# A change to a kernel

A Trainium2 kernel in Tile. Each change is traced through the code before it is run; then its result is given, and at the end why.

## The inputs

From the reference program:

~~~python
kernel_name = 'mk_adj_preln_d1_adj_256_c98efe'
def setup_inputs(seed: int = 0):
    np.random.seed(seed)
    _w = jnp.asarray
    def _rec_inputs():
        import jax
        import jax.numpy as jnp
        _gk = jax.random.key(seed)
        x = 7.22e-05 + 1 * jax.random.normal(jax.random.fold_in(_gk, 1), (32, 512, 256), jnp.float32)
        _w = (1.0 + jnp.arange(512, dtype=jnp.float32)) ** -0.5
        _w = _w / _w.mean()
        _pij = jnp.clip(0.0625 * _w[:, None] * _w[None, :], 0.0, 1.0)
        _a = jax.random.uniform(jax.random.fold_in(_gk, 2), (32, 512, 512)) < _pij
        _a = jnp.logical_or(_a, jnp.swapaxes(_a, -1, -2))
        _a = jnp.logical_or(_a, jnp.eye(512, dtype=bool))
        _af = _a.astype(jnp.float32)
        adj = _af
        return x, adj
    x, adj = _rec_inputs()
    def _L0_gnn_setup():
        import jax, jax.numpy as jnp
        import numpy as np
        from jax import lax
        DIM = 256
        EPS = 1e-05
        def _bn(h, g, b, m, v):
            scale = g / jnp.sqrt(v + EPS)
            return h * scale[None, :, None] + (b - m * scale)[None, :, None]
        def _conv1d(h, w, pad):
            return lax.conv_general_dilated(h, w, window_strides=(1,), padding=[(pad, pad)], dimension_numbers=('NCH', 'OIH', 'NCH'))
        key = jax.random.key(seed)
        ks = jax.random.split(key, 16)
        bs, n, d = (16, 2048, DIM)
        s = 0.05
        return {'x': jax.random.normal(ks[0], (bs, n, d), jnp.float32), 'mask': jnp.ones((bs, n, n), jnp.float32), 'w_se': jax.random.normal(ks[1], (3, d), jnp.float32) * s, 'b_se': jnp.zeros((3,), jnp.float32), 'conv1_w': jax.random.normal(ks[2], (d, d, 1), jnp.float32) * s, 'bn1_g': jnp.ones((d,), jnp.float32), 'bn1_b': jnp.zeros((d,), jnp.float32), 'bn1_m': jnp.zeros((d,), jnp.float32), 'bn1_v': jnp.ones((d,), jnp.float32), 'conv2_w': jax.random.normal(ks[3], (d, d, 17), jnp.float32) * s, 'bn2_g': jnp.ones((d,), jnp.float32), 'bn2_b': jnp.zeros((d,), jnp.float32), 'bn2_m': jnp.zeros((d,), jnp.float32), 'bn2_v': jnp.ones((d,), jnp.float32), 'w_msg': jax.random.normal(ks[4], (d, d), jnp.float32) * s, 'b_msg': jnp.zeros((d,), jnp.float32), 'w_ih': jax.random.normal(ks[5], (3 * d, 2 * d), jnp.float32) * s, 'b_ih': jnp.zeros((3 * d,), jnp.float32), 'w_hh': jax.random.normal(ks[6], (3 * d, d), jnp.float32) * s, 'b_hh': jnp.zeros((3 * d,), jnp.float32)}
    _L0_gnn_all = _L0_gnn_setup()
    _L0_gnn_in = {k: v for k, v in _L0_gnn_all.items() if k in ('w_se', 'b_se', 'conv1_w', 'bn1_g', 'bn1_b', 'bn1_m', 'bn1_v', 'conv2_w', 'bn2_g', 'bn2_b', 'bn2_m', 'bn2_v', 'w_msg', 'b_msg', 'w_ih', 'b_ih', 'w_hh', 'b_hh', )}
    del _L0_gnn_all
    return {
        "x": x,
        "adj": adj,
        "L0_gnn_w_se": _L0_gnn_in["w_se"],
        "L0_gnn_b_se": _L0_gnn_in["b_se"],
        "L0_gnn_conv1_w": _L0_gnn_in["conv1_w"],
        "L0_gnn_bn1_g": _L0_gnn_in["bn1_g"],
        "L0_gnn_bn1_b": _L0_gnn_in["bn1_b"],
        "L0_gnn_bn1_m": _L0_gnn_in["bn1_m"],
        "L0_gnn_bn1_v": _L0_gnn_in["bn1_v"],
        "L0_gnn_conv2_w": _L0_gnn_in["conv2_w"],
        "L0_gnn_bn2_g": _L0_gnn_in["bn2_g"],
        "L0_gnn_bn2_b": _L0_gnn_in["bn2_b"],
        "L0_gnn_bn2_m": _L0_gnn_in["bn2_m"],
        "L0_gnn_bn2_v": _L0_gnn_in["bn2_v"],
        "L0_gnn_w_msg": _L0_gnn_in["w_msg"],
        "L0_gnn_b_msg": _L0_gnn_in["b_msg"],
        "L0_gnn_w_ih": _L0_gnn_in["w_ih"],
        "L0_gnn_b_ih": _L0_gnn_in["b_ih"],
        "L0_gnn_w_hh": _L0_gnn_in["w_hh"],
        "L0_gnn_b_hh": _L0_gnn_in["b_hh"],
    }
~~~

## The kernel

This version passes the check below. Parts that the changes do not touch are left out, as marked.

~~~python
from contextlib import ExitStack
import concourse.bass as bass
import concourse.tile as tile
from concourse import mybir
from concourse.masks import make_identity
from concourse._compat import with_exitstack
F32 = mybir.dt.float32
AF = mybir.ActivationFunctionType
ALU = mybir.AluOpType
PSUM = bass.MemoryType.PSUM
P = 128
EPS = 1e-5
# ... lines 13 to 24 left out
from itertools import islice
G = 4
U = 29
Q = 18
STARTS = (0, 116, 252, 388, 523, 658, 793, 928)
NG = len(STARTS) - 1
UG = max(j - i for i, j in zip(STARTS, STARTS[1:]))
PER = (STARTS[-1] - STARTS[1]) / (NG - 1) / U
# ... lines 33 to 38 stand in the diff
def kernel_body(
    ctx: ExitStack,
    tc: tile.TileContext,
    x: bass.AP,
    adj: bass.AP,
# ... lines 44 to 50 left out
    w_ih: bass.AP,
    w_hh: bass.AP,
    out: bass.AP,
):
    nc = tc.nc
    B, N, D = x.shape
    NT = N // P
    ND = D // P
# ... lines 59 to 62 left out
    const = ctx.enter_context(tc.tile_pool(name="const", bufs=1))
    front = ctx.enter_context(tc.tile_pool(name="front", bufs=2))
    cv = ctx.enter_context(tc.tile_pool(name="cv", bufs=1))
    dram = ctx.enter_context(tc.tile_pool(name="dram", bufs=1, space=bass.MemoryType.DRAM))
    acc = ctx.enter_context(tc.tile_pool(name="acc", bufs=3, space=PSUM))
# ... lines 68 to 71 left out
    late = None
    now = 5.0
    LAG = 0.6
# ... lines 75 to 91 left out
    def matmul(ps, lhsT, rhs, **more):
        nonlocal now
        now += max(0.223, 0.005 + elements(ps) / 600.0)
        nc.tensor.matmul(ps, lhsT, rhs, **more)
# ... lines 96 to 100 left out
        for _ in range(n):
# ... lines 102 to 108 left out
    def later(t, f):
        LATER.append((t, f))
        LATER.sort(key=lambda e: e[0])
    def settle():
        while LATER:
            LATER.pop(0)[1]()
# ... lines 115 to 125 left out
    XS, HT, HB, HR, HR_AT, HG, XN, XR = {}, {}, {}, {}, {}, {}, {}, {}
# ... lines 127 to 133 left out
    def fetch(b, xs=None):
        XS[b] = front.tile([P, NT, D], F32, name="x_sb", bufs=2) if xs is None else xs
        step = NT // 2 if b == 0 else NT
# ... lines 137 to 148 left out
            HR[b] = front.tile([P, ND, N], F32, name="hT", bufs=2)
            nc.sync.dma_start(HR[b], HD[b])
            HR_AT[b] = now + 8.0
    def load_graph(b):
        if b < B and b not in HG and begun > b:
            settle_stores()
            HG[b] = front.tile([P, ND, N], F32, name="hTg", bufs=1)
            nc.sync.dma_start(HG[b], HD[b])
    def load_gates(b):
        if b >= B or b in HB:
            return
        settle_stores()
        HB[b] = late.tile([P, ND, N], F32, name="hTb", bufs=2)
        nc.sync.dma_start(HB[b], HD[b])
        HB_AT[b] = now + 8.0
    def load_conv(b):
        if b < B and b not in XC and evacuated.get(b, 1e9) <= now:
            XC[b] = late.tile([P, ND, N], F32, name="xconv", bufs=2)
            nc.sync.dma_start(XC[b], CD[b])
            XC_AT[b] = now + 7.0
    def residual(b):
        if b not in XC or b in RES or now < max(XC_AT.get(b, 1e9), HB_AT.get(b, 1e9)):
            return
        dve.tensor_tensor(XC[b], XC[b], HB[b], op=ALU.add)
        RES[b] = 1e9
        def relu():
            act.activation(XC[b], XC[b], AF.Relu)
            RES[b] = act.free + LAG
        later(dve.free + 0.3, relu)
    def load_sums(b, d):
        if b < B and (b, d) not in XN:
# ... lines 180 to 185 stand in the diff
    nc.sync.dma_start(vec, vecs)
    w1 = const.tile([P, ND, D], F32)
    nc.sync.dma_start(w1, conv1_w)
    prep_ctx = ExitStack()
    prep = prep_ctx.enter_context(tc.tile_pool(name="prep", bufs=1))
    wraw = prep.tile([P, ND, 2, 3, 3, D], F32)
    nc.gpsimd.memset(wraw[:, :, 0, 0, 0, :], 0.0)
    wflat = wraw.rearrange("p i a b c o -> p i (a b c) o")
    wmsg = const.tile([P, ND, D + 3], F32)
    bmsg = const.tile([P, D + 3], F32)
# ... lines 196 to 199 left out
    def rsqrt(dst, var):
        n = dst.shape[-1]
        t = front.tile([P, 4], F32, name="veps")
        dve.tensor_scalar(t[:, :n], var, EPS, None, op0=ALU.add)
        nc.gpsimd.tensor_tensor(dst, t[:, :n], mhalf[:, :n], op=ALU.pow)
    def bn_affine(name):
        g, bb, m, v = (vec[:, _COL[f"{name}_{k}"] : _COL[f"{name}_{k}"] + ND] for k in "gbmv")
        sc = const.tile([P, ND], F32, name=f"{name}_scale")
        sh = const.tile([P, ND], F32, name=f"{name}_shift")
        rs = front.tile([P, ND], F32, name="bn_rs")
        rsqrt(rs, v)
        dve.tensor_tensor(sc, g, rs, op=ALU.mult)
        t = front.tile([P, ND], F32, name="bn_t")
        dve.tensor_tensor(t, m, sc, op=ALU.mult)
        dve.tensor_tensor(sh, bb, t, op=ALU.subtract)
        return sc, sh
    h1 = const.tile([P, Q * RV], F32)
    def input_of(g):
        return h1[:, : Q * sizes(g)[3]].rearrange("p (q i v) -> p q i v", q=Q, i=ND)
    def zeros(g):
        at = input_of(g)
        for b in range(B + 1):
            v = U * b - STARTS[g]
            if 0 <= v <= sizes(g)[0]:
                nc.gpsimd.memset(at[:, : Q if v == sizes(g)[0] else LEAD, :, v : v + 1], 0.0)
                if v > 0:
                    nc.gpsimd.memset(at[:, Q - 1 : Q, :, v - 1 : v], 0.0)
    zeros(0)
    class Graphs:
        def __init__(self):
            self.masks, self.asked = {}, 0
            self.aug = front.tile([P, NT, 5], F32, name="aug", bufs=1)
            self.augr = front.tile([P, NT, 4, 32], F32, name="augr", bufs=1)
            self.augl = front.tile([P, NT, 32], F32, name="augl", bufs=1)
# ... lines 234 to 236 left out
            self.left = front.tile([P, P], F32, name="left", bufs=1)
            self.right = front.tile([P, N], F32, name="right", bufs=1)
        def ask(self, more):
            for k in range(self.asked, min(self.asked + more, NT * B)):
                b, c = k // NT, k % NT
                m = self.masks[b, c] = front.tile([P, N], F32, name="m_sb", bufs=4)
# ... lines 243 to 245 left out
                for g in range(P // 32 if b >= TURNED else 0):
                    at = c * P + 32 * g
# ... lines 248 to 253 left out
    def norm(b):
# ... lines 255 to 259 left out
        step = NT // 2 if b == 0 else NT
# ... lines 261 to 291 left out
            HT[b] = front.tile([P, ND, N], F32, name="hT", bufs=2)
        ps = bank()
# ... lines 294 to 299 left out
    def conv1(g, b, o):
        hT = HT[b] if g == 0 else HR[b]
        v0, at = U * b - STARTS[g], input_of(g)
        first, last = max(0, -v0), min(U, sizes(g)[0] - v0)
        n0 = Q * first - LEAD if first else 0
        n1 = Q * last + LEAD if last < U else N
        ps = bank()
# ... lines 307 to 311 left out
        parts = [
# ... lines 313 to 326 left out
    def fives(src, n, rv, new, again=None):
        flat = src.rearrange("p q e -> p (q e)")
        def get(k, some=n):
            return src[:, k : k + 3 * some - 2 : 3, :]
        def sub(dst, a, b):
            some = n if a < 3 else n - 1
            dve.tensor_tensor(dst[:, :some, :], get(a, some), get(b, some), op=ALU.subtract)
            if a > 2:
                at = [src[:, 3 * n - 3 + b, :], flat[:, (b - 3) * rv + 1 : (b - 2) * rv + 1]]
                dve.tensor_tensor(
                    dst[:, some, :], flat[:, (a - 3) * rv + 1 : (a - 2) * rv + 1], at[b > 2],
                    op=ALU.subtract,
                )
        def less2(dst, a, b):
            dve.scalar_tensor_tensor(dst, a, -2.0, b, op0=ALU.mult, op1=ALU.add)
        d1 = new()
        sub(d1, 3, 1)
        yield d1
        t = new()
        sub(t, 2, 0)
        yield None
        less2(t, t, d1)
        yield t
        if not again:
            t = new()
        sub(t, 4, 2)
        yield None
        less2(t, d1, t)
        yield t
        f2 = new()
        sub(f2, 3, 2)
        yield None
        t = new()
        sub(t, 2, 1)
        yield None
        less2(t, t, f2)
        yield t
        less2(f2, get(1), f2)
        yield f2
    def phases(name, n, rv, bufs):
        t = cv.tile([P, n * RV], F32, name=name, bufs=bufs)
        return t[:, : n * rv].rearrange("p (q e) -> p q e", e=rv)
    def operands(g):
        rv = sizes(g)[3]
        h = h1[:, : Q * rv].rearrange("p (q e) -> p q e", q=Q)
# ... lines 372 to 378 stand in the diff
        d02 = bass.AP(d0.tensor, d0.offset, [d0.ap[0], (1, 2), (1, rv)])
        dve.tensor_tensor(
            xd, d02, x2[:, 1:2, :].to_broadcast([P, 2, rv]), op=ALU.subtract
        )
        return xd
    WD = [dram.tile([P, 3, ND, D], F32, name=f"wd{n}") for n in range(25)]
    def taps_of(get, new, inplace):
        t = new()
        dve.scalar_tensor_tensor(t, get(1), 2.0, get(0), op0=ALU.mult, op1=ALU.add)
        dve.scalar_tensor_tensor(t, get(2), 4.0, t, op0=ALU.mult, op1=ALU.add)
        yield t
        yield get(0)
        yield get(2)
        t = new()
        dve.tensor_tensor(t, get(0), get(1), op=ALU.subtract)
        dve.tensor_tensor(t, t, get(2), op=ALU.add)
        yield t
        s = t if inplace else new()
# ... lines 397 to 403 stand in the diff
        taken += 1
        return cv.tile([P, ND, D], F32, name="w", bufs=RING)
    def weights_first():
        outer = [
            taps_of(
                lambda k, i=i: wraw[:, i, :, :, k, :],
                lambda i=i: prep.tile([P, 2, 3, D], F32, name=f"g{i}", bufs=1),
# ... lines 411 to 414 left out
        for j1 in ORDER:
            g = []
            for o in outer:
                g.append(next(o))
                yield 0.0
            inner = [
                taps_of(
                    lambda k, i=i: g[i][:, :, k, :],
                    lambda i=i: prep.tile([P, 2, D], F32, name=f"gg{i}", bufs=2),
# ... lines 424 to 477 left out
    def summed(g):
        nonlocal read
        y = None
        _, nh, nz, _ = sizes(g)
        def columns(name, **more):
            return cv.tile([P, NZ], F32, name=name, **more)[:, :nz]
        def add(dst, a, b, op=ALU.add):
            SUMS.append((sums_at, lambda: dve.tensor_tensor(dst, a, b, op=op)))
# ... lines 486 to 504 left out
        for j1 in ORDER:
# ... lines 506 to 525 left out
            add(n2, n1, n2, ALU.subtract)
            more(n1, n1, 2.0, n2, ALU.subtract)
            add(zends, zends, n1[:, None, :].to_broadcast([P, 2, nz]))
            more(z[:, 1, :], n3, 2.0, n2)
            read = summed_to + len(SUMS)
            if j1 == 3:
                def first(z=z):
                    nonlocal y
                    y = cv.tile([P, 9 * NZ], F32, name="y")[:, : 9 * nz].rearrange("p (e f n) -> p e f n", e=3, f=3)
                    for f in range(3):
                        later(dve.free + 0.1, lambda f=f: act.activation(
                            y[:, :, f], z, AF.Copy, scale=float(1 << f)
                        ))
                SUMS.append((None, first))
            elif j1 in (0, 4):
                onto(j1 // 2, z)
            else:
                for f in range(3):
                    onto(f, z, ALU.subtract if (f, j1) == (1, 2) else ALU.add)
        SUMS.append((sums_at, lambda: EVAC.extend(
            (dve.free + 0.3, y, g, b, o) for b in batches(g) for o in range(ND)
        )))
        yield
    EVAC, PARTS = [], []
    def batches(g):
# ... lines 551 to 557 stand in the diff
        v0 = U * b - STARTS[g]
        first, last = max(0, -v0), min(U, nu - v0)
        c = o * nu + v0 + first
        ys = y.rearrange("p e f (h n) -> p (e f) h n", h=2)
        if g == 0 and b < 2:
            if o == 0:
                XC[b] = late.tile([P, ND, N], F32, name="xconv", bufs=2)
            full = N // Q
            for dst, src in (
                (XC[b][:, o, : Q * full].rearrange("p (u h k) -> p k h u", h=2, k=9), ys[:, :, :, c : c + full]),
                (XC[b][:, o, Q * full :], ys[:, : N - Q * full, 0, c + full]),
            ):
                act.activation(
                    dst, src, AF.Identity, bias=bn2_sh[:, o : o + 1], scale=bn2_sc[:, o : o + 1]
                )
# ... lines 573 to 579 stand in the diff
            AF.Identity, bias=bn2_sh[:, o : o + 1], scale=bn2_sc[:, o : o + 1],
        )
        act.free += 0.7
        PARTS.append(act.free + 5.0)
        n0, n1 = Q * first, min(Q * last, N)
        later(act.free + 0.4, lambda: nc.gpsimd.dma_start(CD[b][:, o, n0:n1], part[:, : n1 - n0]))
# ... lines 586 to 593 stand in the diff
    wide = in_product = exp_waits = False
    pair = None
    freed, made, made_at, bank_at = -1, 0, 0.0, 0.0
    def all_operands():
        for g in range(NG):
            yield from operands(g)
    xs = all_operands()
    def operand_some():
        nonlocal freed
        if len(X2) >= min(at_product + 1 + AHEAD, 25 * NG) or len(X2) >= 25 * made:
# ... lines 604 to 607 left out
        if got is not None:
            X2.append(got)
            X_AT.append(dve.free + LAG)
            if len(X2) % 25 == 21:
                freed = len(X2) // 25
        return True
# ... lines 614 to 620 stand in the diff
    def convolution():
        nonlocal at_product, cps, wide, in_product, pair
        def product(ps, *terms, clear=(True, True)):
            for o in range(ND):
                pairs = [
                    (w[k][:, i, o * P : (o + 1) * P], t[:, at + i * (nu + 1) : at + i * (nu + 1) + nu])
                    for k, t, at in terms
                    for i in range(ND)
                ]
                for n, (lhsT, rhs) in enumerate(pairs):
                    matmul(
                        ps[:, o * nu : (o + 1) * nu], lhsT, rhs,
                        start=(n == 0 and clear[o]), stop=(n == len(pairs) - 1),
                        skip_group_check=True,
                    )
        done = None
        def hand():
            nonlocal done, in_product
            in_product = False
            if done is not None:
                got, done = done, None
                sums.send(got)
        for g in range(NG):
            sums = summed(g)
            next(sums)
            nu, nh, nz, rv = sizes(g)
# ... lines 647 to 652 left out
            for n in range(25):
                at_product = m = 25 * g + n
# ... lines 655 to 675 left out
                w, x2 = WS[m], X2[m]
                if g == 0:
                    ps = cps.tile([P, N], F32, name="ps_c")[:, :nz]
                    d0, d1, d2 = (x2[:, 0, :], 0), (x2[:, 1, :], 0), (x2[:, 0, :], 1)
# ... lines 680 to 683 left out
                else:
                    in_product = True
                    ps = [bank_[:, :nh] for bank_ in pair]
                    if n == LONE:
                        for k in range(2):
                            product(ps[k], (1, x2[:, 1 - k, :], k), clear=(True, False))
                    else:
                        product(ps[0], (2, x2[:, 1, :], 0), clear=(True, False))
                        act.activation(ps[1], ps[0], AF.Copy)
                        yield act.free + LAG
                        load_weights(W_BASE[m] + 1)
                        for k in range(2):
                            product(ps[k], (k, XD[m][:, k, :], 0), clear=(False, False))
                        del XD[m]
                WS[m] = X2[m] = None
                done = ps if g > 0 else [ps]
                if g > 0:
                    later(now + 0.3, hand)
                at_product = m + 1
                yield now
                if g > 0:
# ... lines 705 to 718 stand in the diff
        dve.tensor_tensor(msg[:, c, :], ps[:, :D], bmsg[:, :D], op=ALU.add)
        dve.tensor_tensor(gr.aug[:, c, :3], ps[:, D:], bmsg[:, D:], op=ALU.add)
        if c % 2:
            m = msg[:, c - 1 : c + 1, :]
            later(dve.free + 0.3, lambda: act.activation(m, m, AF.Relu))
    def factors():
        aug, augl = gr.aug, gr.augl
        sq = front.tile([P, NT, 3], F32, name="sq")
        dve.tensor_tensor(sq, aug[:, :, :3], aug[:, :, :3], op=ALU.mult)
        dve.tensor_reduce(aug[:, :, 4:5], sq, axis=mybir.AxisListType.X, op=ALU.add)
        dve.tensor_scalar(augl[:, :, :3], aug[:, :, :3], 2.0, None, op0=ALU.mult)
        dve.tensor_scalar(augl[:, :, 3:4], aug[:, :, 4:5], -1.0, None, op0=ALU.mult)
        dve.tensor_copy(
            gr.augr[:, :, :, :5], aug[:, :, None, :].to_broadcast([P, NT, 4, 5])
        )
    def factors_t():
        settle_stores()
        ps = bank()
        turn(ps[:, :P], gr.augl.rearrange("p c k -> p (c k)"))
        act.activation(gr.left, ps[:, :P], AF.Copy)
        ps = bank()
        for c in range(NT):
            turn(ps[:, c * P : (c + 1) * P], gr.augr[:, c].rearrange("p r k -> p (r k)"))
        act.activation(gr.right, ps, AF.Copy)
    def kernel_exp(at):
        nonlocal now, bank_at, exp_waits
        exp_waits = False
        if not wide:
            extra = acc.tile([P, N], F32, name="ps_acc")
# ... lines 748 to 750 left out
        for c in range(NT):
            k = slice(32 * c, 32 * c + 5)
# ... lines 753 to 759 left out
    def masked(b, at, c):
        if (b, c) not in gr.masks:
            gr.ask(NT * b + c + 1 - gr.asked)
        if b < TURNED:
            m, ps = gr.masks.pop((b, c)), bank()
            for k in range(NT):
                turn(ps[:, k * P : (k + 1) * P], m[:, k * P : (k + 1) * P])
            part = at[:, :, c * P : (c + 1) * P]
            dve.tensor_tensor(part, ps.rearrange("p (k n) -> p k n", k=NT), part, op=ALU.mult)
            later(now + 1.0, lambda: gr.ask(1))
            return
        dve.transpose(gr.right, gr.masks.pop((b, c)))
        if c > 0:
            gr.ask(1)
        dve.tensor_tensor(at[:, c, :], gr.right, at[:, c, :], op=ALU.mult)
    def gather(b, msg, at, d):
        ps = bank()
        matmul_sum(ps, [(msg[:, c, d * P : (d + 1) * P], at[:, c, :]) for c in range(NT)])
        sums = gr.right if d == 0 else at[:, 0, :]
        act.activation(sums, ps, AF.Copy)
# ... lines 780 to 782 left out
    def blocks(t, rows, o):
        for g in range(P // 32):
            at = o * P + 32 * g
            nc.sync.dma_start(
                t[32 * g : 32 * g + 32, :].rearrange("i (k j) -> i k j", j=32),
                rows[:, :, at : at + 32],
# ... lines 789 to 795 stand in the diff
        if b >= TURNED:
            yield lambda: b not in NORMS
            yield NORM_AT[b]
            xs = XS.pop(b)
            nc.gpsimd.dma_start(XD_[b].rearrange("(c p) d -> p c d", p=P), xs)
# ... lines 801 to 806 left out
            HT[b] = front.tile([P, ND, N], F32, name="hT", bufs=2)
# ... lines 808 to 815 left out
            if b + 2 < B:
                later(now + 2.0, lambda: load(b + 2))
# ... lines 818 to 838 left out
    def graph(b):
        nonlocal told, exp_waits
# ... lines 841 to 844 left out
        elif b not in HG:
# ... lines 846 to 848 left out
        for c in range(NT):
# ... lines 850 to 853 left out
        yield dve.free + LAG
        load_graph(b + 1)
        factors_t()
        yield act.free + LAG
        settle_stores()
        at = front.tile([P, NT, N], F32, name="at", bufs=1)
# ... lines 860 to 863 left out
        kernel_exp(at)
        yield act.free + 0.3
        for n in range(NT):
            masked(b, at, n)
            if n < NT - 1:
                yield dve.free - 0.2
        settle()
        yield dve.free + LAG
        for d in range(ND):
            gather(b, msg, at, d)
            if d == 0 and b >= TURNED:
# ... lines 875 to 889 stand in the diff
        x_in = []
        def cols(o, g):
            return slice(g * D + o * P, g * D + (o + 1) * P)
        def products(ps, o, g, ks, then=None, of=None, clear=True):
            sources = ((whh, 0), (wih, 0), (wih, ND))
            of = of or ks
            for k in ks:
                w, at = sources[k]
                for i in range(ND):
                    matmul(
                        ps, w[:, at + i, cols(o, g)], hT[:, i, :] if k == 0 else x_in[2 * k - 2 + i],
                        start=(clear and k == of[0] and i == 0), stop=(k == of[-1] and i == ND - 1),
                        skip_group_check=True,
                    )
                if k == ks[-1] and then is not None:
                    then()
                if k == 2 and o == ND - 1 and g == 2:
                    for d in range(ND):
# ... lines 908 to 913 stand in the diff
            )
            later(act.free + 0.3, lambda: mix_last(r, z, o, s))
        def mix_last(r, z, o, s):
            if is_last(o):
                y = XR[b, o]
                dve.tensor_tensor(z[:, s], z[:, s], r[:, s], op=ALU.mult)
                dve.transpose(r[:, s], z[:, s])
# ... lines 921 to 932 stand in the diff
            return b == B - 1 and o == ND - 1
# ... lines 934 to 940 stand in the diff
            dve.scalar_tensor_tensor(y, turned, 0.5, y, op0=ALU.mult, op1=ALU.add)
        def store(y, o, s):
            for g in range(P // 32):
                at = slice(32 * g, 32 * g + 32)
                dst = OB[b][:, s.start // 32 : s.stop // 32, o * P + 32 * g : o * P + 32 * g + 32]
                src = y[at, s].rearrange("i (k j) -> i k j", j=32)
                if is_last(o):
# ... lines 948 to 961 stand in the diff
                    ps_h[:, s], ps_h[:, s], AF.Identity, bias=bn[:, o : o + 1], scale=0.5
                )
            halves = []
            hidden_at = 0.0
            def reset_hidden():
                nonlocal hidden_at
                while halves:
                    ps, s = halves.pop(0)
                    dve.scalar_tensor_tensor(
                        ps[:, s], r[:, s], 1.0, ps[:, s], op0=ALU.add, op1=ALU.mult
                    )
                    hidden_at = dve.free + 0.3
            def reset_later(ps_h, s=slice(0, N)):
                halves.append((ps_h, s))
# ... lines 976 to 1017 stand in the diff
                reset_hidden()
                yield hidden_at
# ... lines 1020 to 1026 stand in the diff
                    matmul(
                        ps[:, s], wih[:, j, cols(o, 2)], x_in[j][:, s],
                        start=False, stop=(j == 2 * ND - 1), skip_group_check=True,
                    )
# ... lines 1031 to 1036 stand in the diff
            return False
        if EVAC if SUMS[0][0] is None else SUMS[0][0] > max(now, dve.free) + 0.1:
            return False
        sum_all(summed_to + 1)
        return True
# ... lines 1042 to 1046 left out
    def background():
        nonlocal turn_of
        if norm_ahead():
            return True
        near = at_product + 2
        first = [(len(WS), prepare_some), (len(X2), operand_some)]
        for n, some in sorted(first, key=lambda e: e[0]):
# ... lines 1054 to 1057 left out
        for m in range(max(25, at_product), min(len(WS), 50)):
# ... lines 1059 to 1061 left out
        for _ in range(3):
# ... lines 1063 to 1066 left out
    def fill():
        while LATER and LATER[0][0] <= now:
            LATER.pop(0)[1]()
        if EVAC:
            evacuate()
        for b in (gating, gating + 1):
            if b in HB:
# ... lines 1074 to 1079 stand in the diff
        for b in range(B):
            yield from graph(b)
    def all_begins():
        for b in range(G, B):
            yield lambda: b in XS and not rows_wait
            yield from begin(b)
    rows_wait = turning = False
    def all_rows():
        nonlocal rows_wait
        for b in range(G):
            yield from begin(b)
            yield act.free + LAG
            yield from rows(0, b)
        for g in range(1, NG):
            for b in batches(g):
                yield lambda: (
                    freed >= g - 1 and begun > b and not turning and at_product >= 25 * g - 4
# ... lines 1097 to 1101 left out
                if b + 1 in batches(g) and b + 1 < begun:
                    later(now + 2.5, lambda b=b: load_row(b + 1))
                yield HR_AT[b]
                yield from rows(g, b)
# ... lines 1106 to 1121 left out
    unused, waits = acc.tile([P, N], F32, name="ps_acc"), 0
    keep_warm(16)
    load(0)
    while 0 in NORMS:
# ... lines 1126 to 1143 left out
    for b in (2, 3):
        at = (b - 2) * NT * D
# ... lines 1146 to 1154 left out
    while streams:
        names = [k for k in streams if hold[k] is None or hold[k]()]
        able = [k for k in names if ready[k] <= now]
        if not able:
# ... lines 1159 to 1161 left out
            if waits % 4 == 3 and not HB:
# ... lines 1163 to 1186 left out
def kernel(**inputs):
# ... lines 1188 to 1192 left out
    given = {k: _np.asarray(v) for k, v in inputs.items()}
# ... lines 1194 to 1209 left out
    for name, a in sent.items():
        a = _np.ascontiguousarray(a)
        arrays[f"in_{name}_dram"] = a
        args.append(nc.dram_tensor(f"in_{name}_dram", a.shape, _mybir.dt.from_np(a.dtype), kind="ExternalInput").ap())
    shape, dtype = _OUT
    args.append(nc.dram_tensor("out_0_dram", shape, _mybir.dt.from_np(_np.dtype(dtype)), kind="ExternalOutput").ap())
# ... lines 1216 to 1219 left out
~~~

## The check

Each version is built for the chip and then run in the instruction-level simulator with its race detector on. The run must end, and the outputs must be finite and agree with the reference within bounds. A version can fail by a data race, a semaphore race, a deadlock, NaN or inf, wrong values, a read of memory that it has not written, or a refusal by the build. The simulator fills memory that was never written with NaN and refuses most reads of bytes that still belong to an earlier tile. Tile gives a tile its slot at its first write; tiles of one tag take their slots in the order in which the code first writes them, while other ready work may be reordered; a deadlock over slots is found when the kernel is built.

## Change 1, to the kernel above

~~~diff
--- before.py
+++ after.py
@@ -33,6 +33,7 @@
 TURNED = 8
 LEAD = 9
 LONE = 6
+HALF = 256
 ORDER = (3, 0, 4, 2, 1)
 GSCALE = (0.5, -0.5, -1.0 / 6.0, 1.0 / 6.0, 1.0)
 @with_exitstack
@@ -180,6 +181,7 @@
             settle_stores()
             XN[b, d] = late.tile([P, N], F32, name="xnb", bufs=2)
             nc.sync.dma_start(XN[b, d], ND_[b, d])
+            XN_AT[b] = now + 6.0
     fetch(0)
     fetch(1)
     vec = const.tile([P, _NCOL], F32)
@@ -372,7 +374,7 @@
         for x1 in fives(h, 6, rv, lambda: phases("x1", 6, rv, 2), again=True):
             yield None
             if x1 is not None:
-                yield from fives(x1, 2, rv, lambda: phases("x2", 2, rv, 7))
+                yield from fives(x1, 2, rv, lambda: phases("x2", 2, rv, 6))
     def ends(x2, rv):
         xd = phases("xd", 2, rv, 2)
         d0 = x2[:, 0, :]
@@ -397,7 +399,9 @@
         dve.scalar_tensor_tensor(s, get(1), 2.0, t, op0=ALU.mult, op1=ALU.add)
         yield s
     WS, W_AT = [], []
-    RING = 9
+    RING = 6
+    PLAIN = 7
+    FIRST_FAST = 1
     W_BASE, taken = [], 0
     def new_w():
         nonlocal taken
@@ -551,7 +555,7 @@
         return range(STARTS[g] // U, (STARTS[g + 1] - 1) // U + 1)
     def evacuate():
         t, y, g, b, o = EVAC[0]
-        if now < t or act.free > now + 0.9 or len(PARTS) > 2 and now < PARTS[-3]:
+        if now < t or act.free > now + 0.9 or len(PARTS) > 1 and now < PARTS[-2]:
             return False
         EVAC.pop(0)
         nu, nh, _, _ = sizes(g)
@@ -573,7 +577,7 @@
             if o == ND - 1:
                 evacuated[b] = XC_AT[b] = act.free + 0.7 + LAG
             return True
-        part = late.tile([P, Q * U], F32, name="part", bufs=3)[:, : Q * (last - first)]
+        part = late.tile([P, Q * U], F32, name="part", bufs=2)[:, : Q * (last - first)]
         act.activation(
             part.rearrange("p (u h k) -> p k h u", h=2, k=9),
             ys[:, :, :, c : c + last - first],
@@ -586,8 +590,8 @@
         if o == ND - 1 and last == U:
             evacuated[b] = PARTS[-1]
         return True
-    AHEAD = 4
-    HB_AT, gating = {}, 0
+    AHEAD, SOON = 3, -1
+    HB_AT, XN_AT, gating = {}, {}, 0
     XC, XC_AT, RES, evacuated = {}, {}, {}, {}
     X2, X_AT, XD = [], [], {}
     at_product = 0
@@ -614,7 +618,7 @@
     prepare, prepare_at = weights_first(), 26.0
     def prepare_some():
         nonlocal prepare_at
-        if len(WS) >= 25 or len(WS) >= at_product + 5 or now < prepare_at:
+        if len(WS) >= 25 or len(WS) >= at_product + 3 or now < prepare_at:
             return False
         prepare_at = next(prepare)
         return True
@@ -705,14 +709,53 @@
                     yield lambda: done is None
             hand()
     def late_pools():
-        nonlocal late, wih, whh
+        nonlocal late, wih, whh, wsum, tsum
         prep_ctx.close()
         late = ctx.enter_context(tc.tile_pool(name="late", bufs=1))
         whh = late.tile([P, ND, 3 * D], F32, name="whh")
         wih = late.tile([P, 2 * ND, 3 * D], F32, name="wih")
         nc.sync.dma_start(whh, w_hh)
         nc.sync.dma_start(wih, w_ih)
-    wih = whh = None
+        wsum = late.tile([P, 2, 3, D], F32, name="wsum")
+        tsum = [
+            [late.tile([P, n, HALF], F32, name=f"t{k}_{j}") for j, n in enumerate((2, 1, 1))]
+            for k in range(2)
+        ]
+    wih = whh = wsum = tsum = None
+    def weight_sums():
+        for k, w in enumerate((whh, wih)):
+            a11, a12 = w[:, 0, :D], w[:, 1, :D]
+            a21, a22 = w[:, 0, D : 2 * D], w[:, 1, D : 2 * D]
+            s1, s2, s4 = (wsum[:, k, j, :] for j in range(3))
+            dve.tensor_tensor(s1, a21, a22, op=ALU.add)
+            dve.tensor_tensor(s2, s1, a11, op=ALU.subtract)
+            dve.tensor_tensor(s4, a12, s2, op=ALU.subtract)
+            dve.tensor_tensor(a21, a11, a21, op=ALU.subtract)
+    OPEN, NEW, NEW_DONE, NEW_B, MIXED = 0, [], [], [FIRST_FAST], [0, 0]
+    UPDATED = [0, 0]
+    T_AT, T_STEP = {}, {}
+    sums_free = [FIRST_FAST, FIRST_FAST]
+    def data_sums(b):
+        step = T_STEP.get(b, 0)
+        if step == 6 or b >= B - PLAIN or sums_free[step > 3] != b:
+            return
+        n, k = divmod(step, 2)
+        if (RES if k else HB_AT).get(b, 1e9) > now:
+            return
+        t = XC[b] if k else HB[b]
+        t13, t2, t4 = tsum[k]
+        if n == 0:
+            dve.tensor_tensor(
+                t13, t[:, :, HALF:], t[:, 0, :].rearrange("p (h n) -> p h n", h=2),
+                op=ALU.subtract,
+            )
+        elif n == 1:
+            dve.tensor_tensor(t2[:, 0], t[:, 1, HALF:], t13[:, 0], op=ALU.subtract)
+        else:
+            dve.tensor_tensor(t4[:, 0], t[:, 1, :HALF], t2[:, 0], op=ALU.subtract)
+        T_STEP[b] = step + 1
+        if k == 1:
+            T_AT[b, n] = dve.free + 0.3
     def messages(b, msg, c):
         ps = bank()[:, : D + 3]
         matmul_sum(ps, [(HG[b][:, i, c * P : (c + 1) * P], wmsg[:, i, :]) for i in range(ND)])
@@ -789,7 +832,7 @@
             )
     def load_res(b, o):
         if (b, o) not in XR:
-            XR[b, o] = late.tile([P, Q * U], F32, name="part", bufs=3)[:, :N]
+            XR[b, o] = late.tile([P, Q * U], F32, name="part", bufs=2)[:, :N]
             blocks(XR[b, o], XB[b], o)
     def begin(b):
         nonlocal begun, turning
@@ -875,15 +918,16 @@
                 gr.ask(1)
             yield now
     def gates(b):
-        nonlocal gating
+        nonlocal gating, OPEN
         load_gates(b)
         gating = b
         if b < B - 1:
             nc.sync.dma_start(out[b], x[b])
         else:
             nc.sync.dma_start(out[b][:, :P], x[b][:, :P])
-        load_sums(b, 0)
-        load_sums(b, 1)
+        if not NEW:
+            load_sums(b, 0)
+            load_sums(b, 1)
         if b == 0:
             yield now + 8.0
         hT = HB[b]
@@ -908,6 +952,7 @@
                         later(now + 2.0, lambda d=d: load_sums(b + 1, d))
                 yield now
         def mix_next(r, ps_n, z, o, s):
+            MIXED[0] += 1
             act.activation(
                 r[:, s], ps_n[:, s], AF.Tanh,
                 bias=vec[:, _COL["b_ih"] + 2 * ND + o : _COL["b_ih"] + 2 * ND + o + 1],
@@ -921,12 +966,14 @@
                 dve.tensor_tensor(y[:, s], r[:, s], y[:, s], op=ALU.add)
                 later(dve.free + 0.4, lambda: store(y, o, s))
                 return
-            t = late.tile([P, N], F32, name="o_sb", bufs=2)
+            t = late.tile([P, N], F32, name="o_sb", bufs=1)
             dve.tensor_tensor(t, hT[:, o, :], r, op=ALU.subtract)
             dve.scalar_tensor_tensor(t, z, 1.0, t, op0=ALU.add, op1=ALU.mult)
             dve.scalar_tensor_tensor(r, t, 0.5, r, op0=ALU.mult, op1=ALU.add)
             later(dve.free, lambda: leave(r, t, o))
         def leave(r, t, o):
+            nonlocal OPEN
+            OPEN -= 1
             dve.transpose(t, r)
             later(dve.free + 0.4, lambda: store(t, o, slice(0, N)))
         def is_last(o):
@@ -934,7 +981,7 @@
         def mix_ahead(z, o):
             load_res(b, o)
             y = XR[b, o]
-            zh, turned = (late.tile([P, Q * U], F32, name="part", bufs=3)[:, :N] for _ in range(2))
+            zh, turned = (late.tile([P, Q * U], F32, name="part", bufs=2)[:, :N] for _ in range(2))
             dve.scalar_tensor_tensor(zh, z, 1.0, hT[:, o, :], op0=ALU.add, op1=ALU.mult)
             dve.tensor_scalar(z, z, -0.5, 0.5, op0=ALU.mult, op1=ALU.add)
             dve.transpose(turned, zh)
@@ -948,14 +995,39 @@
                     (nc.scalar if g % 2 else nc.sync).dma_start(dst, src)
                 else:
                     nc.gpsimd.dma_start(dst, src, accum_op=ALU.add)
-        for o in range(ND):
+        fast = FIRST_FAST <= b < B - PLAIN
+        if b == B - PLAIN:
+            for w, at in ((whh, w_hh), (wih, w_ih)):
+                nc.sync.dma_start(w[:, 0, D : 2 * D], at[:, 0, D : 2 * D])
+        def some_new(n):
+            if not NEW:
+                return
+            yield now
+            hidden, at, then, last = NEW_DONE[0]
+            hidden()
+            yield at()
+            while NEW and n > 0:
+                NEW.pop(0)()
+                n -= 1
+                if last and len(NEW) == 2:
+                    for d in range(ND):
+                        later(now + 0.5, lambda d=d: load_sums(NEW_B[0] + 1, d))
+                if not NEW:
+                    NEW_DONE.pop()
+                    then()
+                    if last:
+                        NEW_B[0] += 1
+                yield now
+        def unit(o):
             r = z = None
             def reset():
                 nonlocal r
-                settle()
                 if is_last(o):
                     load_res(b, o)
-                r = late.tile([P, N], F32, name="r", bufs=2)
+                if not fast:
+                    if OPEN > 1:
+                        settle()
+                    r = late.tile([P, N], F32, name="r", bufs=2)
                 act.activation(r, ps_r, AF.Tanh, bias=brz[:, o : o + 1], scale=0.5)
             def hidden_half(ps_h, s=slice(0, N)):
                 act.activation(
@@ -976,42 +1048,177 @@
                 later(act.free + 0.3, reset_hidden)
             def update():
                 nonlocal z
+                UPDATED[0] += 1
+                if OPEN > 0:
+                    settle()
                 z = late.tile([P, N], F32, name="z")
                 act.activation(
                     z, ps_z, AF.Tanh, bias=brz[:, ND + o : ND + o + 1], scale=0.5
                 )
             def mix(ps_n, s=slice(0, N)):
+                nonlocal OPEN
+                OPEN += 1
+                MIXED[1] += not fast
                 later(now + 0.3, lambda r=r, z=z, o=o: mix_next(r, ps_n, z, o, s))
-            ps_r = acc.tile([P, N], F32, name="ps_acc")
-            ps_h = None
-            yield from products(ps_r, o, 0, (0,), of=(0, 2))
-            if o == 0:
-                ps_h = acc.tile([P, N], F32, name="ps_acc")
-                yield from products(ps_h, o, 2, (0,), lambda: hidden_half(ps_h))
-                yield lambda: RES.get(b, 1e9) < 1e9
-                yield RES[b]
-                x_in.extend([XC[b][:, i, :] for i in range(ND)] + [XN[b, d] for d in range(ND)])
-            yield from products(ps_r, o, 0, (1, 2), reset, (0, 2))
-            if ps_h is None and not is_last(o):
-                ps_h = acc.tile([P, N], F32, name="ps_acc")
-                yield from products(ps_h, o, 2, (0,), lambda: hidden_half(ps_h))
-            if ps_h is not None:
+            if fast:
+                if o == 0:
+                    if b == FIRST_FAST:
+                        weight_sums()
+                    if RES.get(b, 1e9) > now:
+                        yield from some_new(4)
+                        yield lambda: RES.get(b, 1e9) < 1e9
+                        yield RES[b]
+                lo, hi = slice(0, HALF), slice(HALF, N)
+                sources = ((whh, hT), (wih, XC[b]))
+                def term(ps, weight, data, begin=False, end=False):
+                    for k, (w, t) in enumerate(sources):
+                        matmul(
+                            ps, weight(k, w), data(k, t),
+                            start=(begin and k == 0), stop=(end and k == 1), skip_group_check=True,
+                        )
+                def given(i, g):
+                    return lambda k, w: w[:, i, cols(o, g)]
+                def summed_w(j):
+                    return lambda k, w: wsum[:, k, j, o * P : (o + 1) * P]
+                def part_of(i, s):
+                    return lambda k, t: t[:, i, s]
+                def summed_t(j):
+                    at, n = ((0, 0), (0, 1), (1, 0), (2, 0))[j]
+                    return lambda k, t: tsum[k][at][:, n]
+                def hidden(ps, i):
+                    matmul(
+                        ps, whh[:, i, cols(o, 2)], hT[:, i, :],
+                        start=(i == 0), stop=(i == ND - 1), skip_group_check=True,
+                    )
+                    if i == ND - 1:
+                        hidden_half(ps)
+                    yield now
+                def spread(ps, k):
+                    if dve.free < now + SOON:
+                        yield max(now, fifth_at)
+                        dve.tensor_tensor(ps[:, hi], ps_z[:, lo], fifth, op=ALU.add)
+                        return dve.free + 0.3
+                    yield now
+                    act.activation(ps[:, hi], ps_z[:, lo], AF.Copy)
+                    owed.add(k)
+                    return act.free + LAG
+                def settle_owed(ps, k, then):
+                    if k not in owed:
+                        then()
+                        return
+                    dve.tensor_tensor(ps[:, hi], ps[:, hi], fifth, op=ALU.add)
+                    later(dve.free + 0.2, then)
+                ps_r = acc.tile([P, N], F32, name="ps_acc")
+                term(ps_r[:, lo], given(0, 0), part_of(0, lo), begin=True)
+                if UPDATED[0] < UPDATED[1]:
+                    yield now + 0.5
+                    if UPDATED[0] < UPDATED[1]:
+                        settle()
+                ps_z = acc.tile([P, N], F32, name="ps_acc")
+                act.activation(ps_z[:, lo], ps_r[:, lo], AF.Copy)
+                copy_at = act.free + LAG
+                yield now
+                yield from some_new(4 if o == 0 else 2)
+                if o == 0:
+                    for d in range(ND):
+                        load_sums(b, d)
+                    x_in.extend([XC[b][:, i, :] for i in range(ND)] + [XN[b, d] for d in range(ND)])
+                    yield lambda: (b, 1) in T_AT
+                    yield T_AT[b, 1]
+                yield copy_at
+                term(ps_r[:, hi], summed_w(0), summed_t(0))
+                term(ps_r[:, lo], given(1, 0), part_of(1, lo))
+                term(ps_z[:, lo], summed_w(1), summed_t(2))
+                if OPEN > 1:
+                    settle()
+                r = late.tile([P, N], F32, name="r", bufs=2)
+                fifth = r[:, lo]
+                act.activation(fifth, ps_r[:, hi], AF.Copy)
+                fifth_at = act.free + 0.3
+                owed = set()
+                r_at = yield from spread(ps_r, 0)
+                ps_h = None
+                if o == 0 and MIXED[0] == MIXED[1]:
+                    ps_h = acc.tile([P, N], F32, name="ps_acc")
+                    yield from hidden(ps_h, 0)
+                    yield from hidden(ps_h, 1)
+                yield from some_new(4)
+                yield r_at
+                term(ps_z[:, lo], given(0, 1), summed_t(1))
+                if o == ND - 1:
+                    sums_free[0] = b + 1
+                z_at = yield from spread(ps_z, 1)
+                term(ps_r[:, hi], summed_w(2), part_of(1, hi))
+                yield XN_AT[b]
+                yield from products(ps_r, o, 0, (2,), lambda: settle_owed(ps_r, 0, reset), clear=False)
+                if ps_h is None:
+                    if MIXED[0] < MIXED[1]:
+                        yield now + 0.5
+                        if MIXED[0] < MIXED[1]:
+                            settle()
+                    ps_h = acc.tile([P, N], F32, name="ps_acc")
+                    yield from hidden(ps_h, 0)
+                    yield from hidden(ps_h, 1)
                 reset_later(ps_h)
-            else:
-                parts = []
-                for s in (slice(0, N - P), slice(N - P, N)):
-                    ps = acc.tile([P, N], F32, name="ps_acc")
-                    parts.append((ps, s))
-                    for i in range(ND):
-                        matmul(
-                            ps[:, s], whh[:, i, cols(o, 2)], hT[:, i, s],
-                            start=(i == 0), stop=(i == ND - 1), skip_group_check=True,
-                        )
-                    hidden_half(ps, s)
-                    reset_later(ps, s)
-                    yield now
-            ps_z = acc.tile([P, N], F32, name="ps_acc")
-            yield from products(ps_z, o, 1, (0, 1, 2), update)
+                if o == 0:
+                    yield lambda: (b, 2) in T_AT
+                    yield T_AT[b, 2]
+                yield z_at
+                term(ps_z[:, lo], given(1, 1), summed_t(3))
+                if o == ND - 1:
+                    sums_free[1] = b + 1
+                yield now
+                UPDATED[1] += 1
+                yield from products(ps_z, o, 1, (2,), lambda: settle_owed(ps_z, 1, update), clear=False)
+                if o == 0:
+                    load_gates(b + 1)
+                def new(k, i, end, ps_h=ps_h, o=o):
+                    matmul(
+                        ps_h, wih[:, k * ND + i, cols(o, 2)], x_in[2 * k + i],
+                        start=False, stop=end, skip_group_check=True,
+                    )
+                order = (0, 1) if o == 0 else (1, 0)
+                NEW.extend(
+                    (lambda k=k, i=i, n=n: new(k, i, n == 3))
+                    for n, (k, i) in enumerate((k, i) for k in order for i in range(ND))
+                )
+                NEW_DONE.append((reset_hidden, lambda: hidden_at, lambda ps_h=ps_h: mix(ps_h), o == ND - 1))
+                MIXED[1] += 1
+                return
+            elif NEW:
+                yield from some_new(4)
+            if not fast:
+                ps_r = acc.tile([P, N], F32, name="ps_acc")
+                ps_h = None
+                yield from products(ps_r, o, 0, (0,), of=(0, 2))
+                if o == 0:
+                    ps_h = acc.tile([P, N], F32, name="ps_acc")
+                    yield from products(ps_h, o, 2, (0,), lambda: hidden_half(ps_h))
+                    yield lambda: RES.get(b, 1e9) < 1e9
+                    yield RES[b]
+                    x_in.extend([XC[b][:, i, :] for i in range(ND)] + [XN[b, d] for d in range(ND)])
+                yield from products(ps_r, o, 0, (1, 2), reset, (0, 2))
+                if ps_h is None and not is_last(o):
+                    ps_h = acc.tile([P, N], F32, name="ps_acc")
+                    yield from products(ps_h, o, 2, (0,), lambda: hidden_half(ps_h))
+                if ps_h is not None:
+                    reset_later(ps_h)
+                else:
+                    parts = []
+                    for s in (slice(0, N - P), slice(N - P, N)):
+                        ps = acc.tile([P, N], F32, name="ps_acc")
+                        parts.append((ps, s))
+                        for i in range(ND):
+                            matmul(
+                                ps[:, s], whh[:, i, cols(o, 2)], hT[:, i, s],
+                                start=(i == 0), stop=(i == ND - 1), skip_group_check=True,
+                            )
+                        hidden_half(ps, s)
+                        reset_later(ps, s)
+                        yield now
+                ps_z = acc.tile([P, N], F32, name="ps_acc")
+                UPDATED[1] += 1
+                yield from products(ps_z, o, 1, (0, 1, 2), update)
             if o == 0:
                 load_gates(b + 1)
             if not is_last(o):
@@ -1020,7 +1227,7 @@
                 yield from products(
                     ps_h, o, 2, (1, 2) if o == 0 else (2, 1), lambda: mix(ps_h), clear=False
                 )
-                continue
+                return
             later(act.free + 0.2, lambda: mix_ahead(z, o))
             for ps, s in parts:
                 for j in range(2 * ND):
@@ -1031,6 +1238,8 @@
                 mix(ps, s)
                 yield now
             settle()
+        for o in range(ND):
+            yield from unit(o)
     turn_of = 0
     def sum_some():
         if not SUMS:
@@ -1074,6 +1283,7 @@
                 load_conv(b)
                 if dve.free < now + 1.5:
                     residual(b)
+                    data_sums(b)
         while dve.free < now + 1.5 and background():
             pass
     def all_graphs():
~~~

### Trace

1. The hunks, in order:
- `HALF = 256` is added.
- `XN_AT[b]` is set when the neighbour sums are loaded.
- Tag `x2` goes from 7 to 6 slots.
- `RING` goes from 9 to 6. `PLAIN = 7` and `FIRST_FAST = 1` are new.
- `evacuate` throttles on `PARTS[-2]` instead of `PARTS[-3]`.
- Tag `part` goes from 3 to 2 slots in `evacuate`.
- `AHEAD` goes from 4 to 3, `SOON = -1` is new, and `prepare_some` looks 3 ahead instead of 5.
- `late_pools` adds `wsum` and `tsum`.
- `weight_sums` and `data_sums` are new, with counters.
- `load_res` uses tag `part` with 2 slots.
- `gates` postpones `load_sums` while `NEW` is filled.
- `mix_next` counts, and tag `o_sb` goes from 2 slots to 1.
- `mix_ahead` takes `zh` and `turned` from `part` with 2 slots.
- The loop over `o` becomes `unit(o)` with a fast path for b = 1..24. Part of `whh` and `wih` is reloaded at b = 25.
- `fill` calls `data_sums`.

2. Algebra of the fast path. Let A11 = `w[:, 0, :D]`, A12 = `w[:, 1, :D]`, A21 = `w[:, 0, D:2D]`, A22 = `w[:, 1, D:2D]`. `weight_sums` gives S1 = A21+A22, S2 = S1-A11, S4 = A12-S2, and writes A11-A21 over A21. With data blocks B11, B12 (i=0, lo/hi) and B21, B22, `t13` holds B12-B11 and B22-B12, `t2` is B22-T1, and `t4` is B21-T2. `ps_r[lo]` = A11·B11 + A12·B21. `ps_z[lo]` starts as a copy of A11·B11 and gains S2·T2; that is U2. `ps_r[hi]` becomes U2 + S1·T1 + S4·B22. `ps_z[lo]` gains (A11-A21)·T3, is spread to hi with S1·T1, then lo gains A22·(B21-T2). This is Winograd's form, signs included, so the formula is right.

3. Do the matmuls with `start=False` onto `ps_z` add to what ScalarE put there? The Trainium skill's PSUM page says ScalarE and VectorE writes leave the written bits alone, so an earlier matmul must have left them set. Gate uses of `ps_acc` end with matmuls over all 512 columns: `ps_h` is full width, and `products` with key 2 covers `ps_r` and `ps_z`. The other users, `unused` and `extra`, have their matmuls left out, and `bank()` is left out too. For `ps_r[hi]`, the start on lo clears the bank and S1·T1 then sets the hi bits. Nothing printed breaks this, but it cannot be closed fully.

4. Is `fifth` alive long enough? `fifth = r[:, lo]`. The r branch of `settle_owed` adds it before `reset` writes `r`, so key 0 is sound. For key 1, if `spread(ps_z, 1)` takes the ScalarE branch, `owed.add(1)` defers the addition until after z's products. By then `settle_owed(ps_r, 0, reset)` has run or queued `act.activation(r, ps_r, AF.Tanh, ...)`, and in the fast path `reset` allocates no new `r`. The later `dve.tensor_tensor(ps[:, hi], ps[:, hi], fifth, op=ALU.add)` on `ps_z` would then add a tanh instead of S1·T1. The branch depends on `dve.free < now + SOON`, meaning VectorE modelled idle for 1 µs. `fill` keeps `dve.free` near `now + 1.5` while background work exists, so the ScalarE branch looks likely in some of 48 units. That would be finite wrong values, if execution is reached.

5. Slots of `r`, `z` and `o_sb`. Can unit u+1 ask for `r` while unit u-1 still holds one? `update` of unit u runs `settle()` when `OPEN > 0`, which runs `leave` and `store` of u-1 before z of u is written. `t` in `o_sb` with one slot is first written in `mix_next` of u, after that settle. These close.

6. PSUM: `acc` has three banks. At the start of a fast unit the previous `ps_h` is pending, `ps_r` takes one bank, and `ps_z` is claimed only after the `UPDATED` test settles the old z. The new `ps_h` is claimed when `MIXED[0] == MIXED[1]` or after a settle, and by then `some_new` has drained the four pending matmuls. This closes.

7. `tsum`: steps 0-3 of b+1 need `sums_free[0]`, set at o = 1 after T1, T2 and T3 are used; steps 4-5 need `sums_free[1]`, set after T4. The waits on `(b, 1)` and `(b, 2)` in `T_AT` have a producer in `fill`, which serves `gating`. At b = 25 the reload restores `[:, 0, D:2D]` in both weights, while pending `NEW` entries read only `cols(o, 2)`. This closes.

8. Tag `part`, in `evacuate`: one tile is written by ScalarE and read by the DMA queued 0.4 later. A third tile waits for an earlier tile's DMA. The throttle `len(PARTS) > 1 and now < PARTS[-2]` demands that the modelled clock pass a time well beyond the issue of that DMA. No cycle here.

9. Tag `part` in the last unit, b = 31, o = 1, where `is_last(o)` is true. `reset` calls `load_res(b, o)`: `XR[31, 1]` is a `part` tile and `blocks` writes it by DMA. That is slot 1 of 2. Then `later(act.free + 0.2, lambda: mix_ahead(z, o))` runs `mix_ahead`. `y = XR[b, o]` is the same tile. `zh` is first written by `dve.scalar_tensor_tensor(zh, z, 1.0, hT[:, o, :], ...)`, which takes slot 2. `turned` is first written by `dve.transpose(turned, zh)`, which needs a third slot.

10. Can either held slot be free by then? `y` is read afterwards by `dve.scalar_tensor_tensor(y, turned, 0.5, y, ...)`, again in `mix_last`, and by `store`, so slot 1 is held. `zh` is the input of the very transpose that makes the first write of `turned`, so slot 2 cannot be released before that instruction completes. The transpose waits for a release that needs the transpose itself, or for `y`, whose later readers need `turned`. With `bufs=3` the three tiles fitted exactly; all three places that use the tag now say `bufs=2`.

11. Could this be avoided on some path? Only if `mix_ahead` were skipped. For `is_last(o)`, `unit` does not return at `if not is_last(o)` and goes on to the `later` call, and the closing `settle()` runs it at the latest. Batch 31 is plain (`b < B - PLAIN` fails at 25), so this code is traced on every build. Three tiles of equal size under one name in pool `late` share one tag.

12. Ranking. The slot cycle of steps 9-10 is certain on every schedule and appears when the kernel is built, before any value is computed. The overwritten `fifth` of step 4 is likely but depends on modelled times and needs a run. The forecast is a deadlock over the slots of `part`.

Verdict before the run: it deadlocks (chance of passing: 3 in 100).

### Result

The version deadlocked.

~~~text
DeadlockException: Deadlock detected!
Tile part_14014 (needed by I-14017, InstStreamTranspose from kernel.py::90) is waiting for a slot of tag 'part' (without tag= or offset=, a tile's tag is its name) of pool 'late' (bufs=2); all of that tag's slots are held by part_13978, part_14013.
If the tiles on a line above must be live at the same time, raise bufs= for their tag or give some of them another tag.
  line 1426, in kernel: with _tile.TileContext(nc) as tc:
~~~

## Trying a fix

Steps 9 and 10: `part_14014` is likely `turned`, while `part_13978` and `part_14013` are likely `y` and `zh`. A third slot is needed; idle `o_sb` supplies it without extra SBUF. The second edit closes step 4, where `fifth` is lost before z's deferred addition.

~~~diff
--- before.py
+++ after.py
@@ -982,5 +982,6 @@
             load_res(b, o)
             y = XR[b, o]
-            zh, turned = (late.tile([P, Q * U], F32, name="part", bufs=2)[:, :N] for _ in range(2))
+            zh = late.tile([P, Q * U], F32, name="part", bufs=2)[:, :N]
+            turned = late.tile([P, N], F32, name="o_sb", bufs=1)
             dve.scalar_tensor_tensor(zh, z, 1.0, hT[:, o, :], op0=ALU.add, op1=ALU.mult)
             dve.tensor_scalar(z, z, -0.5, 0.5, op0=ALU.mult, op1=ALU.add)
@@ -1095,5 +1096,5 @@
                     yield now
                 def spread(ps, k):
-                    if dve.free < now + SOON:
+                    if k == 1 or dve.free < now + SOON:
                         yield max(now, fifth_at)
                         dve.tensor_tensor(ps[:, hi], ps_z[:, lo], fifth, op=ALU.add)
~~~

`update` settles the previous unit's `leave` and `store` before `mix_ahead`, and the last unit returns from `mix_next` before using `o_sb`, so `turned` can take that slot. `part` then holds only `y` and `zh`; no bytes are added. For z, VectorE reads `fifth` before `reset` overwrites it. The remaining risk is another fault in the new fast path, such as in PSUM written bits or left-out scheduling, that the deadlock hid. Chance of passing: 77 in 100.

The patched version read memory that it had not written, or went out of bounds.

~~~text
RuntimeError: Attempt to read data for sbuf tensor r_3186 (id: 424) accessed memory that's potentially conflicting with
  - r_2707 (line 1031, id: 358)
~~~

### A second try, on top of the first

The first fault is gone: the build's deadlock no longer appears, and a fault it hid now shows. The message says a read through `r_3186` reached bytes still belonging to `r_2707`; line 1031 belongs to `r_2707`. The fast path first writes only `fifth = r[:, lo]`. When key 0 is owed, `settle_owed` queues `reset` at `dve.free + 0.2`, while `reset_later` queues `reset_hidden` at `act.free + 0.3`. If `dve.free` exceeds `act.free` by more than 0.1, `LATER` emits `reset_hidden` first. It reads all 512 columns of `r`, of which 256 are unwritten. The change's `later(dve.free + 0.2, then)` sets this off. `reset` must precede `reset_hidden` in the code's order; calling `then()` directly ensures that for `settle`, `fill` and `some_new` alike.

~~~diff
--- before.py
+++ after.py
@@ -1109,5 +1109,5 @@
                         return
                     dve.tensor_tensor(ps[:, hi], ps[:, hi], fifth, op=ALU.add)
-                    later(dve.free + 0.2, then)
+                    then()
                 ps_r = acc.tile([P, N], F32, name="ps_acc")
                 term(ps_r[:, lo], given(0, 0), part_of(0, lo), begin=True)
~~~

Every fast unit now emits the addition and the full-width `reset` before `reset_later` can queue its reader. Tile makes ScalarE wait for VectorE's write of `ps_r`, so no delay is needed for correctness, and no tile is added. ScalarE work now sits in its queue earlier, which shifts modelled times and could expose another slot or ordering fault. Left-out scheduling code and the values of the fast path remain untested, which keeps the chance moderate. Chance of passing: 77 in 100.

The patched version passed the check.

The run confirms both repairs together; it was not made on a chip. Direct `then()` cures the unwritten read. Whether `k == 1` is needed was not tested alone. Given up are z's ScalarE branch in `spread` and the delay before `reset`. The first forecast's "returns from `mix_next`" should name `mix_last`. The second's "Every fast unit now emits the addition" is too wide: a VectorE `spread` of r leaves none owed.

## Why change 1 failed

The rule that decides the first fault comes from the section on the check and the message: a tile takes its slot at its first write, and tiles live at the same time need as many slots. Before the change `bufs=3` covered all three in `mix_ahead`. The tag `o_sb` can take `turned`, because `update` settles the previous unit's `leave` and `store` before `mix_ahead`, and the last unit's `mix_last` returns before making its own `t`. This removes the third demand instead of hiding it.

The second fault, which the deadlock hid, follows another rule of the check: most reads of bytes that still belong to an earlier tile are refused. A tile written in part holds only that part, and the write that fills the rest has to stand before its full-width reader in the order in which the code emits them. Tile cannot make a read wait for a write that is emitted after it. Before the change `reset` made `r` and wrote all of it at once, as the `then` of `products`, before `reset_later` put anything into `halves`.

On a chip. The build stops while the instructions are being ordered, so no program exists and nothing reaches a chip.

The trace in hindsight. The forecast of a deadlock was right; steps 9 and 10 decided it by counting three live `part` tiles against two slots.

Step 3 is false where it says "Gate uses of `ps_acc` end with matmuls over all 512 columns": the last unit uses slices of 384 and 128 columns, though only after every fast unit. Step 5 is false in "first written in `mix_next` of u": `t` is first written in `mix_last`.

Step 4 goes too far in "so key 0 is sound". `fifth` does live long enough for key 0, but the step did not check `reset` against `reset_hidden`, and there the second fault lay. Its point about key 1 follows from the code, but no run showed wrong values from it: the first patched version already had that edit and stopped at the other read.

Step 3 also rested on left-out users of the banks. The pass of the patched version bears out the outcome of steps 2 and 6 to 8 for the check, and step 3's doubt did not show there.

To carry over. When a change lowers `bufs` of a shared tag, find the place where the most tiles of that tag are live together, special last-iteration code included. Count an instruction's input and its first-written output as both live. When a tile is first written in part and the rest is written from a queued callback, check that nothing emitted before that callback, queued or called directly, can read the bytes that it has yet to write.
